# A change to a kernel

A Trainium2 kernel in raw Bass. Each change is traced through the code before it is run; then its result is given, and at the end why.

## The inputs

From the reference program:

~~~python
kernel_name = 'mk_seq_postln_d1_jaxref_r4_87d275'
~~~

The reference program's inputs, by name, type and shape:

~~~text
L0_attn_u: float32 [2, 2048, 512]
L0_attn_W_in: float32 [2184, 512]
L0_attn_conv_w: float32 [1152, 4]
L0_attn_conv_b: float32 [1152]
L0_attn_dt_bias: float32 [8]
L0_attn_A_log: float32 [8]
L0_attn_D: float32 [8]
L0_attn_norm_w: float32 [1024]
L0_attn_W_out: float32 [512, 1024]
L0_ffn_W_up: float32 [2048, 512]
L0_ffn_W_gate: float32 [2048, 512]
L0_ffn_W_down: float32 [512, 2048]
~~~

## The kernel

This version passes the check below. Parts that the changes do not touch are left out, as marked.

~~~python
class Waits:
    def __init__(self, eng):
        self.eng, self.had = eng, {}
    def wait_ge(self, sem, v):
        if v > self.had.get(id(sem), 0):
            self.had[id(sem)] = v
            self.eng.wait_ge(sem, v)
def build_program(nc, uT, un, win, wdt_d, wout, wffn, par, out):
    import concourse.mybir as mybir
    from contextlib import ExitStack
    F32, F32R, BF16 = mybir.dt.float32, mybir.dt.float32r, mybir.dt.bfloat16
    ALU, AF, AX = mybir.AluOpType, mybir.ActivationFunctionType, mybir.AxisListType.X
    mult, add, sub = ALU.mult, ALU.add, ALU.subtract
    ctx = ExitStack()
    NG, NCH = 16, 32
    base = 16512
    top = [0]
    def sb(name, shape, dt=F32, offset=None):
        size = 2 if dt == BF16 else 4
        for s in shape[1:]:
            size *= s
        size = (size + 31) // 32 * 32
        if offset is None:
            offset = top[0]
            top[0] += size
        return nc.alloc_sbuf_tensor_at("s_" + name, shape, dt, offset=base + offset), offset
    NJ = 17
    whi, o_whi = sb("whi", [128, NJ, 4, 128], F32R)
    wlo, o_wlo = sb("wlo", [128, NJ, 4, 128], F32R)
    wlr, _ = sb("wlr", [128, NJ, 4, 128], F32, o_wlo)
    wohi, _ = sb("wohi", [128, 8, 512], F32R)
    wolo, o_wolo = sb("wolo", [128, 8, 512], F32R)
# ... lines 33 to 49 stand in the diff
    hf, _ = sb("hf", [128, 2, 512], F32, o_bcx + 4096)
    xT, o_xT = sb("xT", [128, 3, 8, 128])
    hh, _ = sb("hh", [128, 3, 512], F32R, o_xT)
    hl, _ = sb("hl", [128, 3, 512], F32R, o_xT + 6144)
# ... lines 54 to 57 left out
    ygl, _ = sb("ygl", [128, 8, 128], F32R, o_yg)
    ygh, _ = sb("ygh", [128, 8, 128], F32R)
    x1n[1] = sb("x1n1", [128, 4, 512], F32, o_yg)[0]
    zs, _ = sb("zs", [128, 8, 256])
    st, _ = sb("st", [128, 4, 128])
    cx, _ = sb("cx", [128, 2, 4, 128])
    cd, _ = sb("cd", [128, 2, 256])
    gm, _ = sb("gm", [128, 4, 128])
    btr, _ = sb("btr", [128, 4, 64])
    rr, _ = sb("rr", [128, 3, 512])
# ... lines 68 to 74 stand in the diff
    sc16, _ = sb("sc16", [128, 8, 16])
    dtv, _ = sb("dtv", [128, 2, 16])
    cum, _ = sb("cum", [128, 2, 16])
    ddt, _ = sb("ddt", [128, 2, 16])
# ... lines 79 to 85 stand in the diff
    wsc, _ = sb("wsc", [128, 16])
    wdr, _ = sb("wdr", [128, 4, 32])
    assert base + top[0] <= nc.sbuf_usable_end, top[0]
    ident, tri, ones = pm[:, 0:128], pm[:, 128:256], pm[:, 256:384]
    convw = pm[:, 384:420].rearrange("p (j k) -> p j k", k=4)
    convb, normw, p24 = pm[:, 420:429], pm[:, 429:437], pm[:, 437:461]
    ps = [ctx.enter_context(nc.psum_tensor("ps%d" % i, [128, 512], F32)) for i in range(8)]
    IPB, MISC = ps[0:3], ps[3]
    B0, B2, B3 = ps[4:6], ps[6], ps[7]
    UB, GB, DB = (ps[0], ps[2]), (ps[1], ps[3]), ps[4:8]
    x1d = nc.dram_tensor("x1_scratch", [4096, 512], F32, kind="Internal").ap()
    ctd = nc.dram_tensor("ct_scratch", [16, 16, 128], F32, kind="Internal").ap()
    def sem(name):
        return ctx.enter_context(nc.semaphore(name))
    def sems(name, n):
        return [sem("%s%d" % (name, i)) for i in range(n)]
    d_w, d_wo = sems("d_w", 17), sems("d_wo", 8)
    d_wdt, d_par, d_u, d_ct, d_ws = sem("d_wdt"), sem("d_par"), sem("d_u"), sem("d_ct"), sem("d_ws")
    d_bc, d_r, d_x1, d_xn = sems("d_bc", 2), sems("d_r", 3), sems("d_x1", 3), sems("d_xn", 2)
    d_o = [sems("d_o%d" % i, 4) for i in range(2)]
    s_whi, s_wlo, s_wlop = sem("whi"), sem("wlo_dve"), sem("wlo_pool")
# ... lines 107 to 113 stand in the diff
    s_cte, s_cum, s_G, s_GM = sem("cte"), sem("cum"), sem("G"), sem("GM")
    s_TR, s_xTe, s_gate = sems("TR", 2), sems("xTe", 2), sems("gate", 2)
    s_seg, s_E, s_expbc, s_M, s_Cexp, s_DI = sem("seg"), sem("E"), sem("expbc"), sem("M"), sem("Cexp"), sem("DI")
    s_dd, s_dec, s_wz, s_xw, s_Y, s_Sd = sem("dd"), sem("dec"), sem("wz"), sem("xw"), sem("Y"), sem("Sd")
    s_ST, s_S, s_ygh, s_sq, s_ygl, s_sqsum = sem("ST"), sem("S"), sem("ygh"), sem("sq"), sem("ygl"), sem("sqsum")
    s_SQ, s_ms, s_rs, s_OP, s_r1, s_ln = sem("SQ"), sem("ms"), sem("rs"), sem("OP"), sem("r1"), sem("ln_step")
    s_ve, s_rs1, s_x1 = sem("ve"), sem("rs1"), sem("x1")
    s_wabs, s_wtot, s_WT, s_scl, s_thr = sem("wabs"), sem("wtot"), sem("WT"), sem("scl"), sem("thr")
    s_lt, s_tern = sem("lt"), sem("tern")
    s_T1, s_x1h, s_x1l = sem("T1"), sem("x1h"), sem("x1l")
    s_up, s_gt, s_sil, s_h, s_hh, s_hl = sem("up"), sem("gt"), sem("sil"), sem("h"), sem("hh"), sem("hl")
    s_down, s_D, s_r2 = sem("down"), sem("D"), sem("r2")
    s_ln2c, s_ve2, s_rs2, s_ln2 = sem("ln2_step"), sem("ve2"), sem("rs2"), sem("ln2")
# ... lines 127 to 141 left out
    def program_pe(e):
# ... lines 143 to 147 left out
        def DT(n):
# ... lines 149 to 154 left out
            for k in range(4):
                i = e.matmul(MISC[32 * k:32 * k + 32, 0:256], wdr[:, k, :], uraw[:, k, :], start=True, stop=True)
            i.then_inc(s_DT, 1)
        def dtT(n):
            w.wait_ge(d_par, 16)
            w.wait_ge(s_dte, n + 1)
            for c in range(2):
                i = e.transpose(MISC[:, 128 * c:128 * c + 128], dts[:, 128 * c:128 * c + 128], ident)
            i.then_inc(s_dtT, 1)
        def ip(n, k):
# ... lines 165 to 171 stand in the diff
                else:
                    w.wait_ge(s_wlop, POOL_LO.index(j) + 1)
                m = 0
                for kk in range(4):
                    for wt, u in ((whi, uhi), (whi, ulo), (wlo, uhi)):
                        o = e.matmul(IPB[r % 3][:, 256 * i:256 * i + 256], wt[:, j, kk, :], u[:, kk, :],
                                     start=(m == 0), stop=(m == 11))
                        m += 1
            o.then_inc(s_ip, 1)
        def CUM(n):
            DA = sc16[:, 7, :]
            w.wait_ge(s_dA, n + 1)
            e.matmul(MISC[:, 0:16], tri, DA, start=True, stop=True)
            e.matmul(MISC[0:16, 32:160], DA, tri, start=True, stop=True).then_inc(s_CUM, 1)
        def G(n):
            w.wait_ge(s_silc, 5 * n + 1)
            w.wait_ge(s_cum, n + 1)
            for c in range(2):
                s = slice(128 * c, 128 * c + 128)
                e.matmul(MISC[:, s], bt[0:64, s], cd[0:64, n % 2, s], start=True, stop=True)
            for c in range(2):
                s = slice(128 * c, 128 * c + 128)
                i = e.transpose(MISC[:, 256 + 64 * c:320 + 64 * c], bt[0:64, s], ident[0:64, 0:64])
            i.then_inc(s_G, 1)
        def TR(c, half):
            n = c // 2
            w.wait_ge(s_silc, 5 * n + 5)
            if c % 2:
                w.wait_ge(s_xTe[half], c)
            elif c:
                w.wait_ge(s_gate[half], c)
            for i in range(4):
                o = e.transpose(B0[half][:, 128 * i:128 * i + 128],
                                xact[:, 4 * half + i, 128 * (c % 2):128 * (c % 2) + 128], ident)
            o.then_inc(s_TR[half], 1)
        def Y(c):
            w.wait_ge(s_DI, c + 1)
            later = c + 1 if c % 2 else c + 2
            for half in range(2):
                w.wait_ge(s_xTe[half], later)
                if c % 2:
                    w.wait_ge(s_gate[half], c)
# ... lines 214 to 234 left out
        def SQ(c):
            w.wait_ge(s_sqsum, c + 1)
            w.wait_ge(s_cst, 1)
            if c == NCH - 1:
                w.wait_ge(s_S, c)
                dst = B3[:, 0:1]
            else:
# ... lines 242 to 247 left out
                dst = MISC[:, 0:1]
            e.matmul(dst, sqs[:], cst[:, 1:2], start=True, stop=True).then_inc(s_SQ, 1)
# ... lines 250 to 261 left out
        def WT():
            w.wait_ge(s_wtot, 1)
            w.wait_ge(s_ms, NCH - 2)
            e.matmul(MISC[:, 0:3], ones, wsc[:, 0:3], start=True, stop=True).then_inc(s_WT, 1)
        def T1(g, k):
            bank = (UB, GB)[k % 2][k // 2]
# ... lines 268 to 278 stand in the diff
                w.wait_ge(s_sil, 16 * (g - 1) + (9 if k == 0 else 11))
            else:
                w.wait_ge(s_h, 16 * (g - 1) + (9 if k == 1 else 11))
            for c in range(4):
                o = e.transpose(bank[:, 128 * c:128 * c + 128], x1n[g % 2][:, c, 128 * k:128 * k + 128], ident)
            o.then_inc(s_T1, 1)
        def free_bank(g, j, mi):
# ... lines 286 to 288 left out
            elif j == 11:
                w.wait_ge(s_x1l, 4 * (g + 1) + (1 if mi == 0 else 2) if g < 7 else 32)
                w.wait_ge((s_sil, s_h)[mi], E - 1)
            elif j == 13:
                w.wait_ge(s_x1l, 4 * (g + 1) + (3 if mi == 0 else 4) if g < 7 else 32)
                w.wait_ge((s_sil, s_h)[mi], E - 1)
            elif j in (10, 12):
# ... lines 296 to 298 left out
        def expert(g, j, mi):
            bank = (UB, GB)[mi][parity(j)]
# ... lines 301 to 305 left out
            for k in range(4):
                for x in (x1h, x1l):
                    o = e.matmul(bank[:], tern[:, j, 512 * mi + 128 * k:512 * mi + 128 * k + 128], x[g % 2][:, k, :],
# ... lines 309 to 311 left out
        def down(g, j):
# ... lines 313 to 316 left out
            for c in range(4):
                if j == 0:
                    if g:
                        w.wait_ge(s_r2, 4 * (g - 1) + c + 1)
                    elif c < 2:
                        w.wait_ge(s_gate[c], NCH)
                    elif c == 2:
# ... lines 324 to 342 left out
        DT(0); ip(0, 0); dtT(0); ip(0, 1); ip(0, 2); ip(0, 3); CUM(0); ip(0, 4); G(0)
        ip(0, 5); ip(0, 6); ip(0, 7); ip(0, 8)
        DT(1); dtT(1); TR(0, 0); TR(0, 1); ip(1, 0); ip(1, 1); TR(1, 1); TR(1, 0); CUM(1); ip(1, 2); ip(1, 3)
        ip(1, 4); Y(0); G(1); ST(0); ip(1, 5); Y(1); OP(0); ip(1, 6); SQ(0); ST(1); ip(1, 7); SQ(1)
        TR(2, 1); TR(2, 0); ip(1, 8); TR(3, 0); TR(3, 1)
        for n in range(2, NG):
            c = 2 * n - 2
            DT(n); OP(c - 1); dtT(n); ip(n, 0); ip(n, 1); ip(n, 2); Y(c); CUM(n); ip(n, 3); ip(n, 4); G(n)
            ST(c); ip(n, 5); OP(c); Y(c + 1); ip(n, 6); SQ(c); ST(c + 1); ip(n, 7); SQ(c + 1)
            TR(c + 2, 1); TR(c + 2, 0); ip(n, 8); TR(c + 3, 0); TR(c + 3, 1)
# ... lines 353 to 363 left out
        for g in range(8):
            for j in range(16):
# ... lines 366 to 370 left out
                elif g:
# ... lines 372 to 375 left out
    def program_act(e):
        w = Waits(e)
        def split_in(j):
            w.wait_ge(d_w[j], 16)
            e.activation(whi[:, j, :, :], wlr[:, j, :, :], AF.Copy).then_inc(s_whi, 1)
        def split_out(k):
            w.wait_ge(d_par, 16)
            w.wait_ge(d_wo[k], 16)
            e.activation(wohi[:, k, :], wolr[:, k, :], AF.Copy, scale=normw[:, k:k + 1]).then_inc(s_wohi, 1)
        def expA():
            w.wait_ge(d_par, 16)
            e.activation(negA[:, 0:8], p24[:, 0:8], AF.Exp)
            e.activation(negA[:, 8:16], p24[:, 0:8], AF.Exp).then_inc(s_expA, 1)
        def f_uhi(n):
            w.wait_ge(d_u, 16 * (n + 1))
            w.wait_ge(s_ip, 9 * n)
            e.activation(uhi[:], uraw[:], AF.Copy).then_inc(s_uhi, 1)
        def f_zs(n, q):
            k = 5 + q
            w.wait_ge(s_ip, 9 * n + k + 1)
# ... lines 396 to 427 stand in the diff
        def f_xTe(c, half):
            w.wait_ge(s_TR[half], c + 1)
            if c >= 3:
                w.wait_ge(s_Y, c - 2)
                w.wait_ge(s_xw, c - 2)
            e.activation(xT[:, c % 3, 4 * half:4 * half + 4, :].rearrange("p h s -> p (h s)"),
                         B0[half][:], AF.Copy).then_inc(s_xTe[half], 1)
        def f_seg(c):
            n, odd, m2 = c // 2, c % 2, c % 2
            w.wait_ge(d_bc[m2], bc_n(c))
            w.wait_ge(s_cum, n + 1)
            if c >= 2:
                w.wait_ge(s_Y, c - 1)
                w.wait_ge(s_sqsum, c - 1)
            for h in range(8):
                o = e.activation(mm[:, m2, h, :], bcx[:, m2, h, :], AF.Relu,
                                 bias=cum[:, n % 2, 8 * odd + h:8 * odd + h + 1], scale=-1.0)
            o.then_inc(s_seg, 1)
        def f_E(c):
            m2 = c % 2
            w.wait_ge(s_seg, c + 1)
            e.activation(mm[:, m2, :, :], mm[:, m2, :, :], AF.Exp, scale=-1.0).then_inc(s_E, 1)
# ... lines 450 to 467 left out
        def f_ygh(c):
            w.wait_ge(s_gate[0], c + 1)
            w.wait_ge(s_gate[1], c + 1)
            e.activation(ygh[:], ygr[:], AF.Copy).then_inc(s_ygh, 1)
        def f_sq(c):
            w.wait_ge(s_gate[0], c + 1)
            w.wait_ge(s_gate[1], c + 1)
            e.activation(mm[:, c % 2, :, :], ygr[:], AF.Square).then_inc(s_sq, 1)
        def wabs(i):
            if i >= 48:
                return
            w.wait_ge(d_ws, 16 * (i + 1))
            e.activation(wst[:], wst[:], AF.Abs, accum_out=wsum[:, i:i + 1]).then_inc(s_wabs, 1)
        def f_x1h(g, k):
            bank = (UB, GB)[k % 2][k // 2]
            w.wait_ge(s_T1, 4 * g + (k + 1 if g else (2, 1, 3, 4)[k]))
# ... lines 484 to 490 stand in the diff
                w.wait_ge(s_ST, NCH - 1)
            else:
                w.wait_ge(s_gt, 16 * (g - 1))
            e.activation(x1h[g % 2][:, k, :], bank[:], AF.Copy).then_inc(s_x1h, 1)
        def f_sil(g, j):
# ... lines 496 to 502 left out
            e.activation(sil[:, E % 2, :], UB[parity(j)][:], AF.Silu, scale=wsc[:, 4:5]).then_inc(s_sil, 1)
        def f_hh(g, j):
# ... lines 505 to 513 left out
            e.activation(hh[:, E % 3, :], hf[:, E % 2, :], AF.Copy).then_inc(s_hh, 1)
        f_uhi(0); split_in(16); split_in(8); expA(); split_in(9); split_in(10); f_xe(0, 0); split_in(12)
        split_in(11); f_spexp(0); split_in(13); split_in(14); f_xe(0, 1); split_in(15); split_in(1); split_in(0)
        f_xe(0, 2); split_in(2); split_in(3); split_in(4); f_silc(0, 0); wabs(0); split_in(7); split_in(6)
        split_out(2); f_silc(0, 1); f_xe(0, 3); f_xe(0, 4); split_out(0); split_in(5); f_zs(0, 0)
        f_seg(0); f_silc(0, 2); f_zs(0, 1); f_silc(0, 3); split_out(4); split_out(6); wabs(1)
        f_zs(0, 2); f_uhi(1); f_silc(0, 4); f_zs(0, 3); f_spexp(1); f_E(0); f_xTe(0, 0); f_xTe(0, 1); f_xe(1, 0)
        split_out(3); f_xe(1, 1); f_dec(0); f_xTe(1, 0); f_dec(1); f_seg(1); f_xe(1, 2)
        split_out(1); split_out(5); f_xTe(1, 1); f_E(1); f_silc(1, 0); f_ygh(0); f_sq(0); wabs(2)
        split_out(7); f_silc(1, 1); f_xe(1, 3); f_silc(1, 2); f_xe(1, 4); f_seg(2); f_silc(1, 3); f_sq(1)
        wabs(3); f_ygh(1); f_zs(1, 0); f_silc(1, 4); f_zs(1, 1); f_zs(1, 2); f_xTe(2, 0); f_xTe(2, 1); f_seg(3)
        for n in range(2, NG):
            c = 2 * n - 2
            f_zs(n - 1, 3); f_xTe(c + 1, 1); f_uhi(n); f_E(c); f_E(c + 1); f_xe(n, 0); f_spexp(n); f_dec(c)
# ... lines 528 to 536 stand in the diff
        c = NCH - 2
        f_zs(NG - 1, 3); f_xTe(c + 1, 1); f_E(c + 1); f_xTe(c + 1, 0); f_sq(c); f_x1h(0, 0); f_ygh(c)
        f_x1h(0, 1); f_x1h(0, 3); f_x1h(0, 2); f_sil(0, 0); f_sq(c + 1); f_sil(0, 1); f_ygh(c + 1)
        f_hh(0, 0); f_hh(0, 1); f_sil(0, 2); f_sil(0, 3); f_hh(0, 2); f_hh(0, 3)
# ... lines 541 to 547 left out
    def program_dve(e):
        w = Waits(e)
        taps_done = [0]
        sp_done = [0]
        def split_in(j):
            w.wait_ge(s_whi, WHI_ORDER.index(j) + 1)
            e.tensor_tensor(wlo[:, j, :, :], wlr[:, j, :, :], whi[:, j, :, :].bitcast(F32), sub).then_inc(s_wlo, 1)
        def split_out(k):
# ... lines 556 to 566 stand in the diff
                o = e.tensor_scalar(di[:, h, :], ident, p24[:, 8 + h:9 + h], None, mult)
            o.then_inc(s_di, 1)
        def f_ulo(n):
            w.wait_ge(s_uhi, n + 1)
# ... lines 571 to 590 stand in the diff
        def f_dte(n):
# ... lines 592 to 611 stand in the diff
            e.scalar_tensor_tensor(NEG, NEG, 2.0, X, mult, sub).then_inc(s_neg, 1)
        def f_dA(n):
            X, NEG, EE, RC, SS, QQ, PP, DA = (sc16[:, i, :] for i in range(8))
            g = n % 2
            w.wait_ge(s_spexp, n + 1)
            sp(e.tensor_scalar(RC, EE, 2.0, None, add))
            w.wait_ge(s_sp, sp_done[0])
            sp(e.reciprocal(RC, RC))
            w.wait_ge(s_sp, sp_done[0])
            sp(e.tensor_tensor(SS, EE, RC, mult))
            w.wait_ge(s_sp, sp_done[0])
            sp(e.tensor_tensor(QQ, SS, SS, mult))
            w.wait_ge(s_sp, sp_done[0])
            sp(e.tensor_scalar(PP, QQ, 1.0 / 15, None, mult))
            for d in (13, 11, 9, 7, 5, 3):
                w.wait_ge(s_sp, sp_done[0])
                sp(e.scalar_tensor_tensor(PP, PP, 1.0 / d, QQ, add, mult))
            w.wait_ge(s_sp, sp_done[0])
            e.scalar_tensor_tensor(PP, PP, 1.0, SS, add, mult)
            sp(e.tensor_scalar(X, X, 0.0, None, ALU.max))
            if n >= 2:
                w.wait_ge(s_M, 2 * n - 2)
                w.wait_ge(s_wz, 2 * n - 2)
            w.wait_ge(s_sp, sp_done[0])
            sp(e.scalar_tensor_tensor(dtv[:, g, :], PP, 2.0, X, mult, add))
            w.wait_ge(s_sp, sp_done[0])
            e.tensor_tensor(DA, dtv[:, g, :], negA[:], mult).then_inc(s_dA, 1)
        def f_cte(n):
            w.wait_ge(s_CUM, n + 1)
            w.wait_ge(d_ct, 16 * n)
            w.wait_ge(s_dtT, n + 1)
            e.tensor_copy(cts[:], MISC[0:16, 32:160]).then_inc(s_cte, 1)
            if n >= 2:
                w.wait_ge(s_seg, 2 * n - 2)
                w.wait_ge(s_dd, 2 * n - 2)
            e.tensor_copy(cum[:, n % 2, :], MISC[:, 0:16]).then_inc(s_cum, 1)
        def f_GM(n):
            q0 = (2 * n) % 4
            w.wait_ge(s_G, n + 1)
            if n >= 2:
                w.wait_ge(s_M, 2 * n - 2)
                w.wait_ge(s_ST, 2 * n - 2)
            e.tensor_tensor(gm[:, q0:q0 + 2, :], MISC[:, 0:256].rearrange("p (c s) -> p c s", c=2),
                            tri.unsqueeze(1).to_broadcast([128, 2, 128]), mult)
            e.tensor_copy(btr[:, q0:q0 + 2, :],
                          MISC[:, 256:384].rearrange("p (c n) -> p c n", c=2)).then_inc(s_GM, 1)
        def f_M(c):
            n, odd, m2 = c // 2, c % 2, c % 2
            w.wait_ge(s_E, c + 1)
            w.wait_ge(s_GM, n + 1)
            w.wait_ge(s_dA, n + 1)
            w.wait_ge(s_sp, sp_done[0])
            for h in range(8):
                o = e.scalar_tensor_tensor(mm[:, m2, h, :], mm[:, m2, h, :],
                                           dtv[:, n % 2, 8 * odd + h:8 * odd + h + 1], gm[:, c % 4, :], mult, mult)
            o.then_inc(s_M, 1)
        def f_dd(c):
            n, odd, m2 = c // 2, c % 2, c % 2
            h16 = slice(8 * odd, 8 * odd + 8)
            w.wait_ge(d_bc[m2], bc_n(c))
            w.wait_ge(s_cum, n + 1)
            if c >= 4:
                w.wait_ge(s_wz, c - 3)
            e.tensor_tensor(ddt[:, n % 2, h16], bcx[:, m2, :, 127], cum[:, n % 2, h16], sub).then_inc(s_dd, 1)
        def f_wz(c):
            n, odd = c // 2, c % 2
            h16 = slice(8 * odd, 8 * odd + 8)
            w.wait_ge(s_dec, c + 1)
            w.wait_ge(s_dA, n + 1)
            if c >= 4:
                w.wait_ge(s_xw, c - 3)
            e.tensor_tensor(wz[:, n % 2, h16], ddt[:, n % 2, h16], dtv[:, n % 2, h16], mult).then_inc(s_wz, 1)
# ... lines 684 to 690 stand in the diff
                            mult).then_inc(s_gate[half], 1)
        def f_S(c):
            sv = st[:].rearrange("p h s -> p (h s)")
            w.wait_ge(s_ST, c + 1)
            w.wait_ge(s_S, c)
            if fresh(c):
                o = e.tensor_copy(sv, B3[:])
            else:
                w.wait_ge(s_Sd, n_mixed(c))
                o = e.tensor_tensor(sv, sv, B3[:], add)
            o.then_inc(s_S, 1)
        def f_sqsum(c):
            w.wait_ge(s_sq, c + 1)
            w.wait_ge(s_SQ, c)
            e.tensor_reduce(sqs[:], mm[:, c % 2, :, :].rearrange("p h t -> p t h"), AX, add).then_inc(s_sqsum, 1)
        def f_ms(c):
            w.wait_ge(s_SQ, c + 1)
            if c >= 2:
                w.wait_ge(s_x1, c - 1)
            sq_ps = B3[:, 0:1] if c == NCH - 1 else MISC[:, 0:1]
            e.tensor_scalar(lnb[:, c % 2, 0:1], sq_ps, 1e-5, None, add).then_inc(s_ms, 1)
        def f_r1(c):
            v, r = lnb[:, c % 2, :], rr[:, c % 3, :]
            w.wait_ge(s_OP, c + 1)
            w.wait_ge(s_rs, c + 1)
            w.wait_ge(d_r[c % 3], 16 * (c // 3 + 1))
            e.scalar_tensor_tensor(r, B2[:], v[:, 1:2], r, mult, add).then_inc(s_r1, 1)
            w.wait_ge(s_r1, c + 1)
            e.bn_stats(v[:, 2:8], r).then_inc(s_ln, 1)
            w.wait_ge(s_ln, 2 * c + 1)
            e.bn_aggr(v[:, 8:10], v[:, 2:8]).then_inc(s_ln, 1)
            w.wait_ge(s_ln, 2 * c + 2)
            e.tensor_scalar(v[:, 10:11], v[:, 9:10], 1e-5, None, add).then_inc(s_ve, 1)
        def f_x1(c):
            v, r = lnb[:, c % 2, :], rr[:, c % 3, :]
            w.wait_ge(s_rs1, c + 1)
            e.tensor_scalar(r, r, v[:, 8:9], v[:, 11:12], sub, mult).then_inc(s_x1, 1)
        def wtot():
            w.wait_ge(s_wabs, 48)
            e.tensor_reduce(wsc[:, 0:3], wsum[:].rearrange("p (m i) -> p m i", m=3), AX, add).then_inc(s_wtot, 1)
        def scales():
            w.wait_ge(s_WT, 1)
            e.tensor_scalar(wsc[:, 4:7], MISC[:, 0:3], 1.0 / 1048576.0, 1e-8, mult, add).then_inc(s_scl, 1)
            w.wait_ge(s_scl, 1)
            e.tensor_scalar(wsc[:, 8:11], wsc[:, 4:7], 0.5, None, mult)
            e.tensor_scalar(wsc[:, 11:14], wsc[:, 4:7], -0.5, None, mult)
            e.tensor_tensor(wsc[:, 14:15], wsc[:, 5:6], wsc[:, 6:7], mult).then_inc(s_thr, 1)
        def ternary(j):
            w.wait_ge(d_w[j], 32)
            w.wait_ge(s_thr, 1)
            w.wait_ge(s_G, NG)
# ... lines 742 to 749 left out
        def f_x1l(g, k):
            bank = (UB, GB)[k % 2][k // 2]
            w.wait_ge(s_x1h, 4 * g + (k + 1 if g else (1, 2, 4, 3)[k]))
            e.tensor_tensor(x1l[g % 2][:, k, :], bank[:], x1h[g % 2][:, k, :].bitcast(F32), sub).then_inc(s_x1l, 1)
        def f_h(g, j):
# ... lines 755 to 761 left out
            e.tensor_tensor(hf[:, E % 2, :], sil[:, E % 2, :], GB[parity(j)][:], mult).then_inc(s_h, 1)
# ... lines 763 to 766 left out
        def f_r2(g, c):
            x = x1n[g % 2][:, c, :]
            w.wait_ge(s_D, 4 * g + c + 1)
            e.scalar_tensor_tensor(x, DB[c][:], wsc[:, 14:15], x, mult, add).then_inc(s_r2, 1)
        def f_ve2(g, c):
# ... lines 772 to 780 left out
            w.wait_ge(s_ln2c, 2 * i + 2)
            e.tensor_scalar(v[:, 10:11], v[:, 9:10], 1e-5, None, add).then_inc(s_ve2, 1)
        def f_ln2(g, c):
# ... lines 784 to 790 stand in the diff
        f_wz(1); f_taps(1, 0); f_taps(1, 1); f_M(1); f_gate(0, 0); f_gate(0, 1); split_out(1); split_out(6); f_GM(1)
        f_S(0); split_out(5); split_out(7); f_taps(1, 2); f_sqsum(0); f_dd(2); f_taps(1, 3); f_gate(1, 0)
# ... lines 793 to 804 stand in the diff
        c = NCH - 2
        f_M(c + 1); f_ms(c - 1); f_r1(c - 1); f_gate(c, 0); f_gate(c, 1); f_S(c); scales(); f_sqsum(c); f_x1l(0, 1)
        f_ms(c); ternary(0); f_x1l(0, 0); f_x1l(0, 2); f_x1l(0, 3); ternary(1); f_gate(c + 1, 0); f_gate(c + 1, 1)
        f_x1(c - 1); ternary(2); f_h(0, 0); f_sqsum(c + 1); f_r1(c); f_hl(0, 0); f_h(0, 1); ternary(3)
        f_ms(c + 1); ternary(4); f_r1(c + 1); f_h(0, 2); f_hl(0, 1); f_h(0, 3); ternary(5); f_x1(c)
        f_hl(0, 2); f_hl(0, 3); ternary(6); ternary(7); f_h(0, 4); ternary(8); f_hl(0, 4); f_h(0, 5); f_hl(0, 5)
        f_h(0, 6); ternary(9); f_hl(0, 6); f_h(0, 7); f_hl(0, 7); f_h(0, 8); ternary(10); f_hl(0, 8); f_h(0, 9)
        f_hl(0, 9); ternary(11); ternary(12); f_x1l(1, 0); f_x1l(1, 1); f_h(0, 10); f_x1(c + 1); f_hl(0, 10)
# ... lines 813 to 833 left out
        f_ln2(7, 3)
    def program_pool(e):
        w = Waits(e)
# ... lines 837 to 869 stand in the diff
            n, m2, cols = c // 2, c % 2, slice(128 * (c % 2), 128 * (c % 2) + 128)
            w.wait_ge(s_expbc, n_mixed(c))
            w.wait_ge(s_silc, 5 * n + 1)
            e.tensor_tensor(cx[:, m2, :, :], cx[:, m2, :, :],
                            cd[:, n % 2, cols].unsqueeze(1).to_broadcast([128, 4, 128]), mult).then_inc(s_Cexp, 1)
        def f_DI(c):
            w.wait_ge(s_M, c + 1)
            w.wait_ge(s_di, 1)
            e.tensor_tensor(mm[:, c % 2, :, :], mm[:, c % 2, :, :], di[:], add).then_inc(s_DI, 1)
        def f_xw(c):
            n, odd, m2 = c // 2, c % 2, c % 2
            h16 = slice(8 * odd, 8 * odd + 8)
            w.wait_ge(s_wz, c + 1)
            w.wait_ge(s_xTe[0], c + 1)
            w.wait_ge(s_xTe[1], c + 1)
            if c >= 2:
                w.wait_ge(s_ST, c - 1)
            e.tensor_tensor(xw[:, m2, :, :], xT[:, c % 3, :, :],
                            wz[:, n % 2, h16].unsqueeze(2).to_broadcast([128, 8, 128]), mult).then_inc(s_xw, 1)
        def f_Sd(c):
            if fresh(c):
                return
            n, odd = c // 2, c % 2
            w.wait_ge(s_Y, c + 1)
            w.wait_ge(s_S, c)
            w.wait_ge(s_dec, c + 1)
            e.tensor_tensor(st[:], st[:], dct[:, n % 2, odd, :].unsqueeze(2).to_broadcast([128, 4, 128]),
                            mult).then_inc(s_Sd, 1)
        def f_ygl(c):
            w.wait_ge(s_ygh, c + 1)
            w.wait_ge(s_sq, c + 1)
            e.tensor_tensor(ygl[:], ygr[:], ygh[:].bitcast(F32), sub).then_inc(s_ygl, 1)
        def f_rs(c):
            w.wait_ge(s_ms, c + 1)
            e.tensor_tensor(lnb[:, c % 2, 1:2], lnb[:, c % 2, 0:1], cst[:, 0:1], ALU.pow).then_inc(s_rs, 1)
        def f_rs1(c):
            w.wait_ge(s_ve, c + 1)
            e.tensor_tensor(lnb[:, c % 2, 11:12], lnb[:, c % 2, 10:11], cst[:, 0:1], ALU.pow).then_inc(s_rs1, 1)
        def f_rs2(g, c):
            w.wait_ge(s_ve2, 4 * g + c + 1)
            e.tensor_tensor(lnb[:, c % 2, 11:12], lnb[:, c % 2, 10:11], cst[:, 0:1], ALU.pow).then_inc(s_rs2, 1)
        e.memset(xT[:, 0, 0, :], 0.0).then_inc(s_zeros, 1)
# ... lines 912 to 928 stand in the diff
            if n == NG - 1:
                f_xw(c + 2)
        c = NCH - 2
        f_DI(c); f_Cexp(c + 1); f_rs(c - 1); f_DI(c + 1); f_Sd(c); f_ygl(c); f_rs1(c - 1); f_rs(c)
        f_ygl(c + 1); f_rs1(c); f_rs(c + 1); f_rs1(c + 1)
# ... lines 934 to 936 left out
    def program_sp(e):
# ... lines 938 to 958 left out
        def load_wst(i):
# ... lines 960 to 962 left out
            e.dma_start(wst[:], wffn[i % 16, :, i // 16, :]).then_inc(d_ws, 16)
# ... lines 964 to 970 left out
        def load_tern(j):
            w.wait_ge(s_ip, 9 * NG)
# ... lines 973 to 975 left out
        def load_x1(g):
            for c in range(4 * g, 4 * g + 4):
                w.wait_ge(d_x1[c % 3], 16 * (c // 3 + 1))
            if g == 0:
                w.wait_ge(s_TR[0], NCH)
                w.wait_ge(s_TR[1], NCH)
            elif g == 1:
# ... lines 983 to 993 left out
        for i, j in enumerate(ORDER):
# ... lines 995 to 997 left out
            if i == 2:
                e.dma_start(pm[:], par).then_inc(d_par, 16)
# ... lines 1000 to 1012 left out
        for n in range(2, NG):
            c = 2 * n - 2
            load_bc(c + 2)
            if n < NG - 1:
# ... lines 1017 to 1019 left out
            if n < NG - 1:
# ... lines 1021 to 1037 left out
        w.wait_ge(d_ct, 16 * NG)
# ... lines 1039 to 1100 left out
~~~

## The check

Each version is built for the chip and then run in the instruction-level simulator with its race detector on. The run must end, and the outputs must be finite and agree with the reference within bounds. A version can fail by a data race, a semaphore race, a deadlock, NaN or inf, wrong values, a read of memory that it has not written, or a refusal by the build. The simulator fills memory that was never written with NaN and refuses most reads of bytes that still belong to an earlier tile. The race detector takes semaphore waits and drains, with what follows from them, as order. Queue order serves between TensorE's matmuls and transposes, except in the row-tile case below; on another engine it does not order a compute instruction's write after an earlier compute instruction's read, whatever the distance. It also counts as data races, when nothing orders them, two engines on one PSUM bank and 32-partition quadrant, reads included; two matmuls from different row tiles of one tiling mode into one bank and quadrant; and two Pool instructions in which different Q7 cores both read or both write the same 16 partitions, the cores being counted from each operand's start partition. A wait on an engine's compute instruction covers its earlier compute instructions. Most reads of SBUF or PSUM bytes last written under another tensor's name are refused, padding included.

## Change 1, to the kernel above

~~~diff
--- before.py
+++ after.py
@@ -33,17 +33,18 @@
     wolr, _ = sb("wolr", [128, 8, 512], F32, o_wolo)
     tern, _ = sb("tern", [128, 16, 1536], F32R, o_whi)
     wraw, _ = sb("wraw", [128, 16, 1536], F32, o_whi)
-    xact, o_xact = sb("xact", [128, 8, 256])
+    xact, o_xact = sb("xact", [128, 8, 260])
     x1n = [sb("x1n0", [128, 4, 512], F32, o_xact)[0], None]
     uraw, o_u = sb("uraw", [128, 4, 256])
     uhi, _ = sb("uhi", [128, 4, 256], F32R)
     ulo, _ = sb("ulo", [128, 4, 256], F32R)
-    xpre, _ = sb("xpre", [128, 5, 259])
     x1h = [sb("x1h0", [128, 4, 512], F32R, o_u)[0], None]
+    wst, _ = sb("wst", [128, 512])
+    sb("gap", [128, 512])
     x1l = [sb("x1l0", [128, 4, 512], F32R, o_u + 8192)[0], None]
-    bcacc, o_bc = sb("bcacc", [128, 256])
+    bcacc, o_bc = sb("bcacc", [128, 260])
     bt, _ = sb("bt", [64, 256])
-    wst, _ = sb("wst", [128, 512])
+    sb("gap2", [128, 256])
     ltm, _ = sb("ltm", [128, 3, 512], BF16, o_bc)
     bcx, o_bcx = sb("bcx", [128, 2, 8, 128])
     sil, _ = sb("sil", [128, 2, 512], F32, o_bcx)
@@ -68,7 +69,7 @@
     di, _ = sb("di", [128, 8, 128])
     NP = 384 + 36 + 9 + 8 + 24
     pm, _ = sb("pm", [128, NP])
-    hal, _ = sb("hal", [128, 2, 9, 3])
+    tail, _ = sb("tail", [128, 2, 9, 3])
     dts, o_dts = sb("dts", [128, 256])
     cts, _ = sb("cts", [16, 128], F32, o_dts)
     sqs, _ = sb("sqs", [128, 128])
@@ -79,7 +80,7 @@
     wz, _ = sb("wz", [128, 2, 16])
     dct, _ = sb("dct", [128, 2, 2, 4])
     negA, _ = sb("negA", [128, 16])
-    dtb, _ = sb("dtb", [128, 16])
+    dtb, _ = sb("dtb", [128, 9])
     cst, _ = sb("cst", [128, 4])
     lnb, _ = sb("lnb", [128, 2, 16])
     wsum, _ = sb("wsum", [128, 48])
@@ -107,7 +108,8 @@
     s_wohi, s_wolo = sem("wohi"), sem("wolo")
     s_expA, s_negA, s_di, s_zeros, s_cst = sem("expA"), sem("negA"), sem("di"), sem("zeros"), sem("cst")
     s_uhi, s_ulo = sem("uhi"), sem("ulo")
-    s_ip, s_ipe, s_halo, s_tap3, s_taps, s_silc = sem("ip"), sem("ipe"), sem("halo"), sem("tapthree"), sem("taps"), sem("silc")
+    s_ip, s_xe, s_zs, s_taps, s_silc = sem("ip"), sem("xe"), sem("zs"), sem("taps"), sem("silc")
+    s_edge, s_zero, s_left = sem("edge"), sem("zero"), sem("left")
     s_tap = sem("tap_step")
     s_DT, s_dte, s_dtT, s_dtr, s_neg = sem("DT"), sem("dte"), sem("dtT"), sem("dtr"), sem("neg")
     s_spexp, s_sp, s_dA, s_CUM = sem("spexp"), sem("sp_step"), sem("dA"), sem("CUM")
@@ -165,7 +167,11 @@
             r = 9 * n + k
             w.wait_ge(s_ulo, n + 1)
             if r >= 3:
-                w.wait_ge(s_ipe, r - 2)
+                n3, k3 = (r - 3) // 9, (r - 3) % 9
+                if k3 < 5:
+                    w.wait_ge(s_taps, 5 * n3 + k3 + 1)
+                else:
+                    w.wait_ge(s_zs, 4 * n3 + k3 - 4)
             for i, j in enumerate(IP_TILES[k]):
                 if j in DVE_LO:
                     w.wait_ge(s_wlo, DVE_LO.index(j) + 1)
@@ -268,11 +274,11 @@
             w.wait_ge(d_xn[g % 2], 16 * (g // 2 + 1))
             if g == 0:
                 if k == 0:
-                    w.wait_ge(s_ipe, 9 * NG - 2)
+                    w.wait_ge(s_zs, 4 * NG - 2)
                 elif k == 1:
-                    w.wait_ge(s_ipe, 9 * NG - 1)
+                    w.wait_ge(s_zs, 4 * NG - 1)
                 elif k == 2:
-                    w.wait_ge(s_ipe, 9 * NG)
+                    w.wait_ge(s_zs, 4 * NG)
                 else:
                     w.wait_ge(s_ms, NCH - 1)
             elif k % 2 == 0:
@@ -396,32 +402,37 @@
             w.wait_ge(s_gate[0], 2 * n)
             w.wait_ge(s_gate[1], 2 * n)
             e.activation(zs[:, 2 * q:2 * q + 2, :].rearrange("p a t -> p (a t)"),
-                         IPB[(9 * n + k) % 3][:], AF.Silu).then_inc(s_ipe, 1)
+                         IPB[(9 * n + k) % 3][:], AF.Silu).then_inc(s_zs, 1)
         def f_xe(n, k):
-            nt = 1 if k == 0 else 2
-            s0 = 4 if k == 0 else 2 * (k % 2)
             w.wait_ge(s_ip, 9 * n + k + 1)
+            w.wait_ge(d_par, 16)
             if k == 0:
-                w.wait_ge(s_taps, 5 * n - 4)
-            elif k >= 3:
-                w.wait_ge(s_taps, 5 * n + k - 1)
-            else:
-                w.wait_ge(s_taps, 5 * n + k - 2)
-            e.activation(xpre[:, s0:s0 + nt, 3:259],
-                         IPB[(9 * n + k) % 3][:, 0:256 * nt].rearrange("p (a t) -> p a t", a=nt),
-                         AF.Copy).then_inc(s_ipe, 1)
+                w.wait_ge(s_silc, 5 * n - 4)
+            else:
+                w.wait_ge(s_TR[0], 2 * n)
+                w.wait_ge(s_TR[1], 2 * n)
+            bank = IPB[(9 * n + k) % 3]
+            for i in range(1 if k == 0 else 2):
+                f = 8 if k == 0 else 2 * (k - 1) + i
+                dst = bcacc[:, 0:256] if k == 0 else xact[:, f, 0:256]
+                o = e.activation(dst, bank[:, 256 * i:256 * i + 256], AF.Identity,
+                                 scale=convw[:, f, 3:4], bias=convb[:, f:f + 1])
+            o.then_inc(s_xe, 1)
         def f_silc(n, k):
-            w.wait_ge(s_taps, 5 * n + k + 1)
+            if n % 8:
+                w.wait_ge(s_edge, 5 * (n - 1 - n // 8) + k + 1)
+            else:
+                w.wait_ge(s_taps, 5 * n + k + 1)
             if k == 0:
                 w.wait_ge(s_G, n)
-                e.activation(bt[:, :], bcacc[0:64, :], AF.Silu)
+                e.activation(bt[:, :], bcacc[0:64, 0:256], AF.Silu)
                 if n >= 2:
                     w.wait_ge(s_Cexp, n_mixed(2 * n - 3))
-                e.activation(cd[0:64, n % 2, :], bcacc[64:128, :], AF.Silu)
-                e.activation(cd[64:128, n % 2, :], bcacc[64:128, :], AF.Silu).then_inc(s_silc, 1)
+                e.activation(cd[0:64, n % 2, :], bcacc[64:128, 0:256], AF.Silu)
+                e.activation(cd[64:128, n % 2, :], bcacc[64:128, 0:256], AF.Silu).then_inc(s_silc, 1)
             else:
                 f0 = 2 * (k - 1)
-                e.activation(xact[:, f0:f0 + 2, :], xact[:, f0:f0 + 2, :], AF.Silu).then_inc(s_silc, 1)
+                e.activation(xact[:, f0:f0 + 2, 0:256], xact[:, f0:f0 + 2, 0:256], AF.Silu).then_inc(s_silc, 1)
         def f_spexp(n):
             w.wait_ge(s_neg, n + 1)
             e.activation(sc16[:, 2, :], sc16[:, 1, :], AF.Exp).then_inc(s_spexp, 1)
@@ -484,7 +495,7 @@
             if g == 0:
                 w.wait_ge(s_DT, NG)
                 w.wait_ge(s_ip, 9 * NG)
-                w.wait_ge(s_taps, 5 * NG)
+                w.wait_ge(s_silc, 5 * NG)
             elif g == 1:
                 w.wait_ge(s_OP, NCH)
                 w.wait_ge(s_sqsum, NCH)
@@ -528,9 +539,9 @@
             f_xTe(c + 1, 0); f_dec(c + 1); f_xe(n, 1)
             if n == 2:
                 wabs(4); wabs(5)
-            wabs(3 * n); f_silc(n, 0); f_xe(n, 2); f_ygh(c)
-            f_sq(c); f_xe(n, 3); f_silc(n, 1); wabs(3 * n + 1); f_xe(n, 4); f_silc(n, 2); f_seg(c + 2)
-            f_silc(n, 3); f_sq(c + 1); wabs(3 * n + 2); f_ygh(c + 1); f_silc(n, 4); f_zs(n, 0); f_zs(n, 1); f_zs(n, 2)
+            wabs(3 * n); f_silc(n, 0); f_xe(n, 2); f_silc(n, 1); f_sq(c); f_ygh(c); f_xe(n, 3); f_silc(n, 2)
+            wabs(3 * n + 1); f_xe(n, 4); f_seg(c + 2); f_silc(n, 3); f_silc(n, 4); f_sq(c + 1); wabs(3 * n + 2)
+            f_ygh(c + 1); f_zs(n, 0); f_zs(n, 1); f_zs(n, 2)
             if n == NG - 1:
                 f_dec(c + 2); f_E(c + 2)
             f_xTe(c + 2, 0); f_xTe(c + 2, 1); f_seg(c + 3)
@@ -556,11 +567,15 @@
             w.wait_ge(s_wohi, WOHI_ORDER.index(k) + 1)
             e.scalar_tensor_tensor(wolo[:, k, :], wolr[:, k, :], normw[:, k:k + 1], wohi[:, k, :].bitcast(F32),
                                    mult, sub).then_inc(s_wolo, 1)
+        def sp(o):
+            sp_done[0] += 1
+            o.then_inc(s_sp, 1)
         def setup():
             w.wait_ge(s_expA, 1)
             e.tensor_scalar(negA[:], negA[:], -1.0, None, mult)
-            e.tensor_copy(dtb[:, 0:8], p24[:, 16:24])
-            e.tensor_copy(dtb[:, 8:16], p24[:, 16:24]).then_inc(s_negA, 1)
+            sp(e.tensor_tensor(dtb[:, 0:8], p24[:, 16:24], ident[:, 0:8], mult))
+            w.wait_ge(s_sp, sp_done[0])
+            e.tensor_reduce(dtb[:, 8:9], dtb[:, 0:8], AX, add).then_inc(s_negA, 1)
         def skip_diag():
             w.wait_ge(d_par, 16)
             for h in range(8):
@@ -571,20 +586,19 @@
             e.tensor_tensor(ulo[:], uraw[:], uhi[:].bitcast(F32), sub).then_inc(s_ulo, 1)
         def f_taps(n, k):
             nt = 1 if k == 0 else 2
-            s0 = 4 if k == 0 else 2 * (k % 2)
-            f0 = 8 if k == 0 else 2 * (k - 1)
-            w.wait_ge(s_halo, 5 * n + k + 1)
-            w.wait_ge(s_tap3, 5 * n + k + 1)
+            bank = IPB[(9 * n + k) % 3]
+            w.wait_ge(s_xe, 5 * n + k + 1)
+            w.wait_ge(s_zero, 5 * n + k + 1)
             first = taps_done[0]
-            for tap in range(3):
+            for shift in (1, 2, 3):
                 for i in range(nt):
-                    f = f0 + i
-                    dst = bcacc[:] if k == 0 else xact[:, f, :]
-                    if tap:
-                        w.wait_ge(s_tap, first + (tap - 1) * nt + i + 1)
-                    o = e.scalar_tensor_tensor(dst, xpre[:, s0 + i, tap:tap + 256], convw[:, f, tap:tap + 1], dst,
-                                               mult, add)
-                    if tap < 2:
+                    f = 8 if k == 0 else 2 * (k - 1) + i
+                    dst = bcacc[:, shift:256 + shift] if k == 0 else xact[:, f, shift:256 + shift]
+                    if shift > 1:
+                        w.wait_ge(s_tap, first + (shift - 2) * nt + i + 1)
+                    o = e.scalar_tensor_tensor(dst, bank[:, 256 * i:256 * i + 256], convw[:, f, 3 - shift:4 - shift],
+                                               dst, mult, add)
+                    if shift < 3:
                         taps_done[0] += 1
                         o.then_inc(s_tap, 1)
             o.then_inc(s_taps, 1)
@@ -592,20 +606,13 @@
             w.wait_ge(s_DT, n + 1)
             w.wait_ge(s_dtT, n)
             w.wait_ge(d_ct, 16 * n)
-            e.tensor_copy(dts[:], MISC[:, 0:256]).then_inc(s_dte, 1)
-        def sp(o):
-            sp_done[0] += 1
-            o.then_inc(s_sp, 1)
+            w.wait_ge(s_negA, 1)
+            e.tensor_scalar(dts[:], MISC[:, 0:256], dtb[:, 8:9], None, add).then_inc(s_dte, 1)
         def f_dtr(n):
             X, NEG = sc16[:, 0, :], sc16[:, 1, :]
             w.wait_ge(s_dtT, n + 1)
-            if n:
-                w.wait_ge(s_CUM, n)
-            else:
-                w.wait_ge(s_negA, 1)
+            w.wait_ge(s_CUM, n)
             sp(e.tensor_reduce(X, MISC[:, 0:256].rearrange("p (c k h) -> p c h k", c=2, k=4)[:, :, 0:8, :], AX, add))
-            w.wait_ge(s_sp, sp_done[0])
-            sp(e.tensor_tensor(X, X, dtb[:], add))
             w.wait_ge(s_sp, sp_done[0])
             sp(e.tensor_scalar(NEG, X, 0.0, None, ALU.min))
             w.wait_ge(s_sp, sp_done[0])
@@ -684,7 +691,7 @@
         def f_gate(c, half):
             n = c // 2
             w.wait_ge(s_Y, c + 1)
-            w.wait_ge(s_ipe, 9 * n + 7 + 2 * half)
+            w.wait_ge(s_zs, 4 * n + 2 + 2 * half)
             w.wait_ge(s_OP, c)
             e.tensor_tensor(ygr[:, 4 * half:4 * half + 4, :], B0[half][:].rearrange("p (h s) -> p h s", h=4),
                             zs[:, 4 * half:4 * half + 4, 128 * (c % 2):128 * (c % 2) + 128],
@@ -784,7 +791,7 @@
             v, x = lnb[:, c % 2, :], x1n[g % 2][:, c, :]
             w.wait_ge(s_rs2, 4 * g + c + 1)
             e.tensor_scalar(x, x, v[:, 8:9], v[:, 11:12], sub, mult).then_inc(s_ln2, 1)
-        f_ulo(0); split_in(16); split_in(8); f_dte(0); split_in(9); setup(); f_dtr(0); split_in(10); split_in(11)
+        f_ulo(0); split_in(16); split_in(8); setup(); f_dte(0); split_in(9); f_dtr(0); split_in(10); split_in(11)
         f_dA(0); f_taps(0, 0); skip_diag(); f_cte(0); f_taps(0, 1); f_taps(0, 2); f_dd(0); f_taps(0, 3); f_dd(1)
         f_GM(0); split_out(0); f_taps(0, 4)
         f_dte(1); f_ulo(1); split_out(4); f_dtr(1); f_dA(1); split_out(3); f_wz(0); split_out(2); f_cte(1); f_M(0)
@@ -793,12 +800,12 @@
         f_gate(1, 1); f_taps(1, 4); f_dd(3); f_ms(0); f_sqsum(1); f_r1(0); f_S(1); f_x1(0)
         for n in range(2, NG):
             c = 2 * n - 2
-            f_ms(c - 1); f_dte(n); f_ulo(n); f_M(c); f_dtr(n); f_dA(n); f_wz(c); f_r1(c - 1); f_wz(c + 1)
-            f_taps(n, 0); f_M(c + 1); f_gate(c, 1); f_cte(n); f_gate(c, 0); f_sqsum(c); f_GM(n); f_taps(n, 1)
-            f_taps(n, 2); f_S(c); f_dd(c + 2); f_taps(n, 3); f_gate(c + 1, 1); f_gate(c + 1, 0); f_x1(c - 1)
+            f_ms(c - 1); f_dte(n); f_ulo(n); f_M(c); f_dtr(n); f_r1(c - 1); f_dA(n); f_wz(c); f_wz(c + 1)
+            f_taps(n, 0); f_taps(n, 1); f_M(c + 1); f_gate(c, 0); f_gate(c, 1); f_cte(n); f_taps(n, 2); f_sqsum(c)
+            f_GM(n); f_S(c); f_taps(n, 3); f_taps(n, 4); f_dd(c + 2); f_x1(c - 1); f_gate(c + 1, 0); f_gate(c + 1, 1)
             if n < NG - 1:
                 f_dd(c + 3)
-            f_taps(n, 4); f_ms(c); f_sqsum(c + 1)
+            f_ms(c); f_sqsum(c + 1)
             if n == NG - 1:
                 f_M(c + 2); f_wz(c + 2); wtot()
             f_r1(c); f_S(c + 1); f_x1(c)
@@ -837,33 +844,17 @@
         def split_in(j):
             w.wait_ge(s_whi, WHI_ORDER.index(j) + 1)
             e.tensor_tensor(wlo[:, j, :, :], wlr[:, j, :, :], whi[:, j, :, :].bitcast(F32), sub).then_inc(s_wlop, 1)
-        def f_halo(n, k):
-            nt = 1 if k == 0 else 2
-            s0 = 4 if k == 0 else 2 * (k % 2)
-            f0 = 8 if k == 0 else 2 * (k - 1)
-            w.wait_ge(s_ipe, 9 * n + k + 1)
-            w.wait_ge(s_halo, 5 * n + k - 4)
-            if n % 8 == 0:
-                e.memset(xpre[:, s0:s0 + nt, 0:3], 0.0)
-            else:
-                e.tensor_copy(xpre[:, s0:s0 + nt, 0:3], hal[:, (n - 1) % 2, f0:f0 + nt, :])
-            e.tensor_copy(hal[:, n % 2, f0:f0 + nt, :], xpre[:, s0:s0 + nt, 256:259]).then_inc(s_halo, 1)
-        def f_tapa(n, k):
-            nt = 1 if k == 0 else 2
-            s0 = 4 if k == 0 else 2 * (k % 2)
-            f0 = 8 if k == 0 else 2 * (k - 1)
-            w.wait_ge(d_par, 16)
-            w.wait_ge(s_ipe, 9 * n + k + 1)
-            if k == 0:
-                w.wait_ge(s_silc, 5 * n - 4)
-            else:
-                w.wait_ge(s_TR[0], 2 * n)
-                w.wait_ge(s_TR[1], 2 * n)
-            for i in range(nt):
-                f = f0 + i
-                dst = bcacc[:] if k == 0 else xact[:, f, :]
-                o = e.tensor_scalar(dst, xpre[:, s0 + i, 3:259], convw[:, f, 3:4], convb[:, f:f + 1], mult, add)
-            o.then_inc(s_tap3, 1)
+        def f_edge(n, k):
+            first, nt = (8, 1) if k == 0 else (2 * (k - 1), 2)
+            def cols(a):
+                return bcacc[:, a:a + 3].unsqueeze(1) if k == 0 else xact[:, first:first + 2, a:a + 3]
+            w.wait_ge(s_taps, 5 * n + k + 1)
+            if n % 8:
+                w.wait_ge(s_left, 5 * n + k - 4)
+                e.tensor_tensor(cols(0), cols(0), tail[:, (n - 1) % 2, first:first + nt, :], add).then_inc(s_edge, 1)
+            e.tensor_copy(tail[:, n % 2, first:first + nt, :], cols(256)).then_inc(s_left, 1)
+            w.wait_ge(s_left, 5 * n + k + 1)
+            e.memset(cols(256), 0.0).then_inc(s_zero, 1)
         def f_Cexp(c):
             if fresh(c):
                 return
@@ -912,17 +903,19 @@
         e.memset(cst[:, 0:1], -0.5)
         e.memset(cst[:, 1:2], 1.0 / 1024.0).then_inc(s_cst, 1)
         w.wait_ge(s_cst, 1)
-        f_tapa(0, 0); f_halo(0, 0); split_in(12); split_in(13); split_in(14); f_tapa(0, 1); split_in(0)
-        f_halo(0, 1); split_in(15); f_tapa(0, 2); split_in(1); f_halo(0, 2); split_in(2); split_in(3)
-        split_in(7); f_tapa(0, 3); split_in(6); f_halo(0, 3); split_in(5); split_in(4); f_tapa(0, 4); f_halo(0, 4)
-        f_Cexp(0); f_tapa(1, 0); f_halo(1, 0); f_xw(0); f_tapa(1, 1); f_halo(1, 1); f_DI(0); f_Cexp(1)
-        f_tapa(1, 2); f_halo(1, 2); f_DI(1); f_ygl(0); f_xw(1); f_tapa(1, 3); f_halo(1, 3); f_tapa(1, 4)
-        f_halo(1, 4); f_rs(0); f_ygl(1); f_Sd(1); f_rs1(0)
+        e.memset(bcacc[:, 256:259], 0.0).then_inc(s_zero, 1)
+        for k in range(4):
+            e.memset(xact[:, 2 * k:2 * k + 2, 256:259], 0.0).then_inc(s_zero, 1)
+        f_edge(0, 0); split_in(12); split_in(13); split_in(14); split_in(0)
+        f_edge(0, 1); split_in(15); split_in(1); f_edge(0, 2); split_in(2); split_in(3)
+        split_in(7); split_in(6); f_edge(0, 3); split_in(5); split_in(4); f_edge(0, 4)
+        f_Cexp(0); f_edge(1, 0); f_xw(0); f_edge(1, 1); f_DI(0); f_Cexp(1)
+        f_edge(1, 2); f_DI(1); f_ygl(0); f_xw(1); f_edge(1, 3);
+        f_edge(1, 4); f_rs(0); f_ygl(1); f_Sd(1); f_rs1(0)
         for n in range(2, NG):
             c = 2 * n - 2
-            f_Cexp(c); f_DI(c); f_tapa(n, 0); f_rs(c - 1); f_halo(n, 0); f_tapa(n, 1); f_Sd(c); f_halo(n, 1)
-            f_xw(c); f_tapa(n, 2); f_halo(n, 2); f_ygl(c); f_xw(c + 1); f_rs1(c - 1); f_DI(c + 1); f_Cexp(c + 1)
-            f_tapa(n, 3); f_halo(n, 3); f_tapa(n, 4); f_halo(n, 4); f_rs(c)
+            f_Cexp(c); f_DI(c); f_rs(c - 1); f_edge(n, 0); f_xw(c); f_xw(c + 1); f_edge(n, 1); f_rs1(c - 1); f_Sd(c)
+            f_DI(c + 1); f_Cexp(c + 1); f_edge(n, 2); f_ygl(c); f_edge(n, 3); f_edge(n, 4); f_rs(c)
             if n == NG - 1:
                 f_Cexp(c + 2)
             f_Sd(c + 1); f_ygl(c + 1); f_rs1(c)
~~~

### Trace

1. The diff, in order.
- Layout: `xact` and `bcacc` grow to 260 columns; `xpre` goes; `wst` moves under `x1l0`, where `gap` is added, and `gap2` is added under `ltm`.
- `hal` becomes `tail`; `dtb` becomes 9 columns.
- Semaphores: `s_ipe`, `s_halo`, `s_tap3` go; `s_xe`, `s_zs`, `s_edge`, `s_zero`, `s_left` come.
- PE: waits of `ip` and `T1(0,k)`.
- ACT: `f_xe` now computes tap 3 plus bias from PSUM; `f_silc`, `f_x1h` waits; steady order.
- DVE: `sp` moved, `setup`, `f_taps` from PSUM with shifts, `f_dte` adds bias, `f_dtr`, `f_gate`, orders.
- Pool: `f_edge` replaces `f_halo` and `f_tapa`; memsets; orders.

2. Layout. `x1n0` is 8192 bytes inside `xact`'s 8320. From `o_u`: uraw 0, uhi 4096, ulo 8192, wst 12288, gap 14336 to 16384; `x1l0` is 8192 to 16384. `ltm` is 3072 bytes; bcacc 1056 + bt 1024 + gap2 1024 = 3104. The total shrinks by 1952. Could `x1l0` overwrite `wst` too early? `wtot` waits `s_wabs` 48 on DVE before any `f_x1l`. Closed.

3. Convolution values. `f_xe` writes b + w3·x[t] at 0:256. Shift s adds x·w[3-s] into `dst[:, shift:256 + shift]`, which gives w2, w1, w0 at t-1, t-2, t-3. Columns 256:259 hold what the next chunk's first three columns lack. `f_edge` adds `tail[:, (n - 1) % 2]` only when n % 8 is nonzero, so n=8 starts a fresh sequence. The values agree.

4. Zero columns. Is each spill area zero before its taps? Five initial increments make `s_zero` 5; edge(n,k) makes it 5+5n+k+1. taps(n,k) waits 5n+k+1: for n=0 the initial memset of that k; for n=15, k=4 it is 80, edge(14,4). The memset waits `s_left` 5n+k+1, after the copy that reads the columns.

5. `s_edge` counts. n=1: k+1. n=7: 30+k+1. n=9: 5·(9-1-1)=35, and seven earlier chunks give 35. n=15: 65+k+1, total 70. For n=8 `s_taps` alone serves, because no addition happens; the Silu touches 0:256 and Pool 256:259.

6. `tail` write after read on Pool: edge(n,k) overwrites the parity that edge(n-1,k) read. Queue order does not serve. Edge(n,k) waits `s_taps` 5n+k+1, whose taps waited for edge(n-1,k)'s memset, later than that read. Closed, n=8 included.

7. Buffer reuse. `f_xe(n,0)` waits `s_silc` 5n-4, the Silu of chunk n-1; others wait both `s_TR` at 2n. Those follow the edge additions through Silu. The tap chain waits `s_tap` `first + (shift - 2) * nt + i + 1`, the preceding shift of the same tile, for nt 1 and 2.

8. PSUM. ip with r=12 waits taps 6, (1,0); r=9 waits zs 2, q=1 of chunk 0. Taps wait `s_xe`, so ACT has left the bank before DVE reads it, and PE returns only after taps. T1(0,0) waits zs 62, r=141 in bank 0; 63 and 64 serve the banks 1 and 2. Gates: 4n+2+2·half are q=1 and q=3. The PSUM input of `scalar_tensor_tensor` is single, which the Trainium skill's PSUM page allows for VectorE.

9. dt bias. `p24[:, 16:24]` times the identity's first eight columns keeps bias[p] on partition p<8; the reduction puts it in column 8 and zero elsewhere. In `dts` only the k=0 row group is raised, so the sum over four k adds it once. `w.wait_ge(s_sp, ...)` orders product and reduction; `f_dte` waits `s_negA`, and the `negA` scaling is earlier on DVE. `s_expA` carries `d_par`.

10. Startup cycle? DVE `setup` needs expA, after split_in(16), (8) on ACT. Pool's edge(0,0) needs taps(0,0), after dA(0), after spexp(0); none needs Pool's splits. CUM(0) stands after ip(0,3), which needs taps 1, issued before `f_cte(0)`. Edge(0,1) stands after splits 12, 13, 14, 0. For n=1, `f_xe(1,1)` on ACT waits TR(1,*), which need xTe(0,*) already issued on ACT; dec(0) follows. Closed.

11. Steady cycle, n=2, c=2. DVE r1(1) waits OP(1) and rs(1); Pool rs(1) follows DI(2), whose M(2) is earlier on DVE. A Cexp(2), where not fresh, waits `s_expbc`, raised in f_E(2), which ACT issues before spexp(2). ip(2,3) and ip(2,4) need taps 11 and 12, both before `f_cte`. Edge(2,2) needs taps(2,2), which follows cte(2). CUM(2) stands before ip(2,3) and after Y(2), which needs DI(2). xe(2,4) follows silc(2,2), hence edge(2,2). OP(2) needs ygl(2), after edge(2,2). No cycle. n=15 differs only by added calls after these.

12. Aliases at the end. Could Pool's memset of bcacc at n=15 meet DVE's `ltm`? Pool's rs(28) follows edge(15,4), and DVE's r1(28) waits `s_rs` 29 before any ternary. Closed.

13. `xact[:, 6, 256:259]` lies at bytes 7264 to 7276, inside `x1n0`'s c=3. Does load_x1(0)'s DMA follow edge(15,4)'s memset? `s_TR` 32 gives silc 80 and `s_edge` 70, which comes just before that copy and memset. The printed waits of `load_x1` do not cover it directly. A store of x1(28) earlier on SP would: `f_x1(28)` waits rs1(28), after the edge on Pool. The SP lines that decide this are left out, so no failure is proven.

14. Operand forms: Identity with pointer scale and bias is a plain ACTIVATE; `f_edge` uses SBUF only, with matching [128, nt, 3] shapes and 16-partition core ownership unchanged.

15. Forecast: no certain fault was found. The riskiest new accesses are the last spill copy and memset under `x1n0`, open only as far as unseen SP lines; the other new spill accesses are closed among the convolution's own calls by `s_zero`, `s_left`, `s_tap` and the `s_taps` wait in `f_edge`, under `ltm` by `s_rs` and under `x1n0` by `s_edge`. A pass is expected, with a data race as the main alternative.

Verdict before the run: it passes the check (chance of passing: 69 in 100).

### Result

The version passed the check. It also gave the right result on a Trainium2 chip.

## Why change 1 passed

A near version deadlocked:

~~~text
DeadlockException: Deadlock detected!
simulate(): machine quiescent with 76 timeline(s) still parked — deadlock:
  core 0 I-10156: parked on SemWait { wait: SyncWait { sync_type: semaphore, id: 173, ant_name: Some("neg"), wait_mode: sem_ge_imm, wait_value: Some(1), wait_reg: None }, receive_overhead_ns: 8 }
  core 0 I-12576: parked on SemWait { wait: SyncWait { sync_type: semaphore, id: 154, ant_name: Some("negA"), wait_mode: sem_ge_imm, wait_value: Some(1), wait_reg: None }, receive_overhead_ns: 7 }
[cut]
~~~

From that version to this one:

~~~diff
--- before.py
+++ after.py
@@ -792,5 +792,5 @@
             w.wait_ge(s_rs2, 4 * g + c + 1)
             e.tensor_scalar(x, x, v[:, 8:9], v[:, 11:12], sub, mult).then_inc(s_ln2, 1)
-        f_ulo(0); split_in(16); split_in(8); f_dte(0); split_in(9); setup(); f_dtr(0); split_in(10); split_in(11)
+        f_ulo(0); split_in(16); split_in(8); setup(); f_dte(0); split_in(9); f_dtr(0); split_in(10); split_in(11)
         f_dA(0); f_taps(0, 0); skip_diag(); f_cte(0); f_taps(0, 1); f_taps(0, 2); f_dd(0); f_taps(0, 3); f_dd(1)
         f_GM(0); split_out(0); f_taps(0, 4)
~~~

The most fragile point is the new DVE start order. `f_dte` now contains `w.wait_ge(s_negA, 1)`, because it adds `dtb[:, 8:9]`. The only increment of `s_negA` ends `setup()`, on the same DVE queue.

The version that passes issues `split_in(8); setup(); f_dte(0)`. `setup` itself waits for `s_expA`, and ACT reaches `expA()` after `f_uhi(0)`, `split_in(16)` and `split_in(8)`, none of which needs `f_dte`.

The near version issues `f_dte(0); split_in(9); setup()`. Its `f_dte(0)` waits for an increment that stands behind it, which matches the instruction parked on "negA" at 1. With no `s_dte`, PE cannot run `dtT(0)`, DVE does not reach `f_dtr(0)`, and `f_spexp(0)` on ACT likely is the one parked on "neg" at 1.

The old kernel could use `f_dte(0)` before `setup()`, since its `f_dte` was a plain copy without that wait; `f_dtr(0)` waited for `s_negA`, after `setup()`.

The rule comes from the code and the deadlock message: an in-order queue cannot pass a wait whose only increment it issues later.

The trace in hindsight. The forecast was right. Steps 9 and 10 come nearest to the deciding point: one names the `s_negA` wait of `f_dte`, the other shows that `expA` is reachable. Neither says that `setup()` stands before `f_dte(0)`, the fact on which the near version fails. One detail is false: step 11 says that n=15 differs only by added calls, but at n=15 DVE also leaves out `f_dd(c + 3)`; this does not touch the result. Step 11 rests in part on the left-out lines of `f_E` and `OP`. Step 13 rests on left-out SP lines; the pass settles its doubt for the simulator's detector, so the unseen lines order the `load_x1(0)` DMA after the last memset, by a path that is not printed.

To carry over. When a change moves a semaphore wait into an earlier helper, as the bias add did with `s_negA`, check in the start-up call list of that engine that the call holding the only increment comes before the first call that waits.
